# A change to a kernel

A Trainium2 kernel in raw Bass. Each change is traced through the code before it is run; then its result is given, and at the end why.

## The inputs

From the reference program:

~~~python
kernel_name = 'mk_vit_tower_d4_tok_img1024_r4_225faa'
~~~

The reference program's inputs, by name, type and shape:

~~~text
x: float32 [32, 3, 96, 96]
L0_tok_weight: float32 [256, 768]
L0_tok_class_token: float32 [1, 1, 256]
L0_tok_pos_embedding: float32 [1, 1, 256]
L0_attn_Wq: float32 [256, 256]
L0_attn_Wk: float32 [256, 256]
L0_attn_Wv: float32 [256, 256]
L0_attn_u: float32 [16, 16]
L0_attn_v: float32 [16, 16]
L0_attn_Wo: float32 [256, 256]
L0_attn_bo: float32 [256]
L0_ffn_w1: float32 [1024, 256]
L0_ffn_conv_w: float32 [1024, 1, 3]
L0_ffn_conv_b: float32 [1024]
L0_ffn_w2: float32 [256, 1024]
L1_attn_W1: float32 [256, 256]
L1_attn_b1: float32 [256]
L1_attn_W2: float32 [16, 256]
L1_attn_b2: float32 [16]
L1_attn_W3: float32 [16, 256]
L1_attn_b3: float32 [16]
L1_attn_A: float32 [256, 16]
L1_ffn_W1: float32 [4, 256, 1024]
L1_ffn_b1: float32 [4, 1024]
L1_ffn_W2: float32 [4, 1024, 256]
L1_ffn_b2: float32 [4, 256]
L1_ffn_Wu: float32 [256, 1]
L1_ffn_bu: float32 [1]
L2_attn_W_in: float32 [256, 1024]
L2_attn_conv_w: float32 [4, 1, 512]
L2_attn_conv_b: float32 [512]
L2_attn_W_x: float32 [512, 96]
L2_attn_W_dt: float32 [64, 512]
L2_attn_b_dt: float32 [512]
L2_attn_A_log: float32 [512, 16]
L2_attn_D: float32 [512]
L2_attn_W_out: float32 [512, 256]
L2_ffn_router_w: float32 [256, 16]
L2_ffn_gate_w: float32 [16, 256, 256]
L2_ffn_up_w: float32 [16, 256, 256]
L2_ffn_down_w: float32 [16, 256, 256]
L3_attn_w_ln1: float32 [256]
L3_attn_w_ln2: float32 [256]
L3_attn_W_qkvz: float32 [256, 3072]
L3_attn_W_ba: float32 [256, 16]
L3_attn_conv_w: float32 [2048, 4]
L3_attn_dt_bias: float32 [8]
L3_attn_A_log: float32 [8]
L3_attn_gate_norm_w: float32 [128]
L3_attn_W_out: float32 [1024, 256]
L3_attn_W_router: float32 [256, 8]
L3_attn_W_gate_e: float32 [8, 256, 128]
L3_attn_W_up_e: float32 [8, 256, 128]
L3_attn_W_down_e: float32 [8, 128, 256]
L3_ffn_w_ln1: float32 [256]
L3_ffn_Wq: float32 [256, 1024]
L3_ffn_Wkva: float32 [256, 64]
L3_ffn_Wkvb: float32 [32, 512]
L3_ffn_Wo: float32 [1024, 256]
L3_ffn_w_ln2: float32 [256]
L3_ffn_Wgate: float32 [256, 8]
L3_ffn_expert_bias: float32 [8]
L3_ffn_Wg: float32 [8, 256, 128]
L3_ffn_Wu: float32 [8, 256, 128]
L3_ffn_Wd: float32 [8, 128, 256]
L3_ffn_sWg: float32 [1, 256, 128]
L3_ffn_sWu: float32 [1, 256, 128]
L3_ffn_sWd: float32 [1, 128, 256]
~~~

## The kernel

This version passes the check below. Parts that the changes do not touch are left out, as marked.

~~~python
import math
from contextlib import ExitStack
import concourse.bass as bass
import numpy as np
from concourse import mybir
ALU = mybir.AluOpType
ACT = mybir.ActivationFunctionType
F32 = mybir.dt.float32
F32R = mybir.dt.float32r
BF16 = mybir.dt.bfloat16
U32 = mybir.dt.uint32
X = mybir.AxisListType.X
P = 128
B, S, D = 32, 37, 256
G = 3
TT = G * S
NT = 11
T = NT * TT
KC = D // P
NCH = 3
# ... lines 21 to 31 left out
def armed(nc, stack, names):
    made = {n: nc.alloc_semaphore(n) for n in names.split()}
    stack.callback(lambda: nc.clear_and_free_semaphores(list(made.values())))
    return made
# ... lines 36 to 38 left out
def bufs(nc, stack):
    def sb(name, shape, dt=F32):
        return stack.enter_context(nc.sbuf_tensor(name, shape, dt))
    def ps(name, shape, dt=F32):
        return stack.enter_context(nc.psum_tensor(name, shape, dt))
    return sb, ps
def chain(eng, sem, at=0):
    n = [0]
    def link(ins):
        n[0] += 1
        ins.then_inc(sem, 1)
        eng.wait_ge(sem, at + n[0] + 1)
    link.count = lambda: n[0]
    return link
def flat2(ap):
    return ap.rearrange("p a d -> p (a d)")
# ... lines 55 to 57 left out
    for _ in range(times):
        nc.tensor.matmul(out, ident[:, :], ident[:, :], start=True, stop=True)
def norm_transpose(nc, name, h, xT, ident, eps, center, w_dram=None, w_plus=0.0, x_tok=None, turn=True,
                   loads=(), ahead=(), arms=()):
    with ExitStack() as stack:
        sb, ps = bufs(nc, stack)
# ... lines 64 to 67 left out
        xn = x_tok if x_tok is not None else sb(f"{name}_xn", [TT, NT, D])
# ... lines 69 to 110 left out
                nc.vector.tensor_scalar(w[:, :], w[:, :], w_plus, None, ALU.add).then_inc(s["w_ready"], 1)
# ... lines 112 to 179 left out
        sb, ps = bufs(nc, stack)
        parts = [(0, 2), (2, 5), (5, 8), (8, NT)]
# ... lines 182 to 365 left out
        sb, ps = bufs(nc, stack)
# ... lines 367 to 747 left out
    SP = S + 2
    with ExitStack() as stack:
        sb, ps = bufs(nc, stack)
# ... lines 751 to 753 left out
        cw = sb("f_cw", [P, FC, 3])
# ... lines 755 to 984 left out
GROUPS = [(0, 4), (4, 8), (8, NT)]
# ... lines 986 to 993 left out
        sb, ps = bufs(nc, stack)
# ... lines 995 to 1001 left out
        small = norm_small(sb, "g")
        (w, bias, _), loads = linear(sb, "gp", d["g_w"], W, d["g_bias"])
# ... lines 1004 to 1092 left out
def fresh(nc, stack, names):
    made = {n: nc.alloc_semaphore(n) for n in names.split()}
    nc.all_engine_barrier()
    stack.callback(lambda: nc.clear_and_free_semaphores(list(made.values())))
    return made
HALVES = [(0, 6), (6, NT)]
ACT_TILES = (2, 5, 9)
def norm_dve(nc, dve, s, link, h, xn, small, eps, center, w=None, w_plus=0.0, scale=1.0):
    stats, mv, var, half, rstd, shift = small
    nc.vector.memset(half[:, :], -0.5)
    for a, b in HALVES:
        for t in range(a, b):
            last = nc.vector.bn_stats(stats[:, t, :], h[:, t, :])
        link(last)
        for t in range(a, b):
            last = nc.vector.bn_aggr(mv[:, t, :], stats[:, t, :])
        link(last)
        mean, v = (flat2(mv[:, a:b, k:k + 1]) for k in range(2))
        if center:
            ins = nc.vector.tensor_scalar(var[:, a:b], v, scale, eps, ALU.mult, ALU.add)
        else:
            link(nc.vector.tensor_tensor(shift[:, a:b], mean, mean, ALU.mult))
            ins = nc.vector.scalar_tensor_tensor(var[:, a:b], v, eps, shift[:, a:b], ALU.add, ALU.add)
        ins.then_inc(s["var"], 1)
    if w is not None:
        dve.wait_ge(s["w_loaded"], 16)
        nc.vector.tensor_scalar(w[:, :], w[:, :], w_plus, None, ALU.add).then_inc(s["w_ready"], 1)
        dve.wait_ge(s["w_ready"], 1)
    for n, (a, b) in enumerate(HALVES):
        dve.wait_ge(s["rstd"], n + 1)
        if center:
            nc.vector.scalar_tensor_tensor(shift[:, a:b], flat2(mv[:, a:b, 0:1]), -1.0, rstd[:, a:b], ALU.mult,
                                           ALU.mult).then_inc(s["shift"], 1)
        for t in range(a, b):
            if t in ACT_TILES:
                continue
            if center:
                ins = nc.vector.tensor_scalar(xn[:, t, :], h[:, t, :], mv[:, t, 0:1], rstd[:, t:t + 1],
                                              ALU.subtract, ALU.mult)
            else:
                ins = nc.vector.tensor_scalar(xn[:, t, :], h[:, t, :], rstd[:, t:t + 1], None, ALU.mult)
            ins.then_inc(s["x_dve"], 1)
def norm_pool(nc, pool, s, small):
    stats, mv, var, half, rstd, shift = small
    for n, (a, b) in enumerate(HALVES):
        pool.wait_ge(s["var"], n + 1)
        nc.gpsimd.tensor_tensor(rstd[:, a:b], var[:, a:b], half[:, a:b], ALU.pow).then_inc(s["rstd"], 1)
def norm_act(nc, act, s, h, xn, small, center):
    stats, mv, var, half, rstd, shift = small
    for t in ACT_TILES:
        n = sum(t >= b for _, b in HALVES)
        if center:
            act.wait_ge(s["shift"], n + 1)
            ins = nc.scalar.activation(xn[:, t, :], h[:, t, :], ACT.Identity, scale=rstd[:, t:t + 1],
                                       bias=shift[:, t:t + 1])
        else:
            act.wait_ge(s["rstd"], n + 1)
            ins = nc.scalar.activation(xn[:, t, :], h[:, t, :], ACT.Copy, scale=rstd[:, t:t + 1])
        ins.then_inc(s["x_act"], 1)
def norm_turn(nc, pe, s, xn, ident, at, filled=6):
    warm(nc, at(0, 0)[:, 0:P], ident, filled)
    pe.wait_ge(s["var"], 1)
    warm(nc, at(0, 0)[:, 0:P], ident, filled)
    for g, (a, b) in enumerate(GROUPS):
        for k in range(KC):
            for t in range(a, b):
                if k == 0:
                    before = sum(x < t for x in ACT_TILES)
                    if t in ACT_TILES:
                        pe.wait_ge(s["x_act"], before + 1)
                    else:
                        pe.wait_ge(s["x_dve"], t - before + 1)
                last = nc.tensor.transpose(at(g, k)[:, (t - a) * TT:(t - a + 1) * TT], xn[:, t, k * P:(k + 1) * P],
                                           ident[0:TT, 0:TT])
            last.then_inc(s["turned"], 1)
def norm_small(sb, name):
    return [sb(f"{name}_{n}", shape) for n, shape in (
        ("stats", [TT, NT, 6]), ("mv", [TT, NT, 2]), ("varb", [TT, NT]), ("halfb", [TT, NT]), ("rstdb", [TT, NT]),
        ("shiftb", [TT, NT]))]
NORM_SEMS = "v w_loaded w_ready var rstd shift x_dve x_act turned xt_dve xt_act"
def normed_experts(nc, name, h, acc, xT, ident, eps, center, w_norm, w_plus, w_dram, E, U, FC, gated, layer, extra,
# ... lines 1174 to 1189 left out
    with ExitStack() as stack:
        sb, ps = bufs(nc, stack)
# ... lines 1192 to 1198 left out
        xn = sb(f"{name}_xn", [TT, NT, D])
        small = norm_small(sb, name)
        wn = sb(f"{name}_wn", [P, KC]) if w_norm is not None else None
        xh, xl = (sb(f"{name}_x{i}b", [P, KC, T + 1], F32R) for i in "hl")
# ... lines 1203 to 1292 left out
        def _(pe):
# ... lines 1294 to 1305 left out
            def up(i, u, g, first=False):
                lo, hi = GROUPS[g]
                N = (hi - lo) * TT
# ... lines 1309 to 1376 left out
        def _(act):
# ... lines 1378 to 1385 left out
            def main(i, u, m):
                g, f = divmod(m, FC)
                lo, hi = GROUPS[g]
                N = (hi - lo) * TT
# ... lines 1390 to 1451 left out
        def _(dve):
# ... lines 1453 to 1456 left out
            def turn_copy(g):
                a, b = GROUPS[g]
                dve.wait_ge(n["turned"], KC * g + 1)
                nc.vector.tensor_scalar(xT[:, 0, a * TT:b * TT], turned(g, 0)[:, 0:(b - a) * TT],
                                        wn[:, 0:1] if wn is not None else 1.0, None, ALU.mult
                                        ).then_inc(n["xt_dve"], 1)
            def x_low(g):
                a, b = GROUPS[g]
                end = b * TT + (b == NT)
                for k in (1, 0):
                    dve.wait_ge(n["xh"], KC * g + (2 if k == 0 else 1))
                    nc.vector.tensor_tensor(xl[:, k, a * TT:end], xT[:, k, a * TT:end],
                                            xh[:, k, a * TT:end].bitcast(F32), ALU.subtract).then_inc(n["xl"], 1)
# ... lines 1470 to 1553 left out
            def unit(i, u, g, before):
                lo, hi = GROUPS[g]
                N = (hi - lo) * TT
# ... lines 1557 to 1598 left out
def turned_experts(nc, d, h, xT, ident, w0, w0_in):
# ... lines 1600 to 1609 left out
    with ExitStack() as stack:
        sb, ps = bufs(nc, stack)
# ... lines 1612 to 1615 left out
        xn = room[0:TT, :].rearrange("p (t d) -> p t d", d=D)
        u, a = room[:, 0:TV], room[:, TV:2 * TV]
        small = norm_small(sb, "e")
        xh, xl = (sb(f"e_x{i}b", [P, KC, T + 1], F32R) for i in "hl")
# ... lines 1620 to 1733 left out
        def _(act):
# ... lines 1735 to 1752 left out
            def main(m):
                e, g = units[m // FC]
                N = COLS[g][1] - COLS[g][0]
# ... lines 1756 to 1760 left out
            def high(m):
                N = hid(m).stop - hid(m).start
# ... lines 1763 to 1779 left out
        def _(dve):
            link = chain(dve, n["v"], -1)
            norm_dve(nc, dve, n, link, h, xn, small, 1e-5, True)
            def turn_copy(g):
                lo, hi = COLS[g]
                dve.wait_ge(n["turned"], KC * g + 1)
                nc.vector.tensor_scalar(xT[:, 0, lo:hi], turned(g, 0)[:, 0:hi - lo], 1.0, None, ALU.mult
                                        ).then_inc(n["xt_dve"], 1)
            def x_low(g):
                lo, hi = COLS[g]
                for k in (1, 0):
                    dve.wait_ge(n["xh"], KC * g + (2 if k == 0 else 1))
                    nc.vector.tensor_tensor(xl[:, k, lo:hi], turned(g, k)[:, 0:hi - lo],
                                            xh[:, k, lo:hi].bitcast(F32), ALU.subtract).then_inc(n["xl"], 1)
# ... lines 1794 to 1801 left out
            def gates(e, lo, hi, steps):
                wide = [P, (hi - lo) // S, S]
                over, part = (rank[:, i, e:e + 1, :].broadcast_to(wide) for i in range(2))
# ... lines 1805 to 1824 left out
            def low(m):
                N = hid(m).stop - hid(m).start
# ... lines 1827 to 1857 left out
        sb, ps = bufs(nc, stack)
# ... lines 1859 to 1875 left out
def stage_scan(nc, d, h, xT, ident):
    DI, R, N, K = 512, 64, 16, 4
    C = DI // P
    SP = S + K - 1
    NB = (B + 1) // NCH
    with ExitStack() as stack:
        sb, ps = bufs(nc, stack)
# ... lines 1883 to 1898 left out
        with ExitStack() as inner:
# ... lines 1900 to 1903 left out
            cw = sb2("s_cw", [P, C, K])
# ... lines 1905 to 1907 left out
            small = norm_small(sb2, "sn")
# ... lines 1909 to 1911 left out
            xn = e[0:TT, :, :].rearrange("p t x -> p (t x)")[:, 0:NT * D].rearrange("p (t x) -> p t x", x=D)
            acc = [one[:, :, :].rearrange("p t x -> p (t x)")[:, k * T:(k + 1) * T].rearrange("p (b j) -> p b j", j=S)
                   for k in range(2)]
            pp = ps2("s_ppb", [P, 8, BANK])
# ... lines 1916 to 2081 left out
            def _(dve):
# ... lines 2083 to 2090 left out
                for c in range(C):
                    dve.wait_ge(sg["tap0"], c + 1)
                    for k in range(1, K):
                        ins = nc.vector.scalar_tensor_tensor(acc[c % 2], xp[c % 2][:, :, k:k + S], cw[:, c, k:k + 1],
# ... lines 2095 to 2113 left out
        with ExitStack() as inner:
# ... lines 2115 to 2155 left out
            def _(act):
                act.wait_ge(s["c_zero"], 2)
                for k, (u, n) in enumerate(at):
# ... lines 2159 to 2161 left out
                    for c in range(HC):
                        last = nc.scalar.activation(da[k % 2][:, c * CH:(c + 1) * CH], delta[:, t, c0 + c, :], ACT.Exp,
                                                    scale=a[:, n, c0 + c:c0 + c + 1])
# ... lines 2165 to 2283 left out
def router(sb, name, w_dram, bias_dram, iota_dram, E):
    layer, loads = linear(sb, name, w_dram, E, bias_dram)
# ... lines 2286 to 2293 left out
def capacity_experts(nc, d, x, xT, layer, tables, w, w_in, w_dram, h, ident):
# ... lines 2295 to 2298 left out
    CW = J * PASS
    RB, XB, LEAD = len(w), 4, 4
    w_r, bias_r, _ = layer
    iota, base, sel, ranks, token = tables
    with ExitStack() as stack:
        sb, ps = bufs(nc, stack)
# ... lines 2305 to 2331 left out
        xh = [sb(f"me_xh{b}", [P, KC, CW], F32R) for b in range(2)]
        xl = [sb(f"me_xl{b}", [P, KC, CW], F32R) for b in range(2)]
# ... lines 2334 to 2342 left out
        turned = [pu[0][:, 0, :], pu[0][:, 1, :], pu[1][:, 0, :]]
# ... lines 2344 to 2430 left out
        def _(pe):
# ... lines 2432 to 2458 left out
            def turn(e):
# ... lines 2460 to 2512 left out
        def _(dve):
# ... lines 2514 to 2521 left out
            nc.vector.tensor_tensor(p[:, :, :], logits[:, :, :], mx[:, :].unsqueeze(2).broadcast_to(wide),
                                    ALU.subtract).then_inc(s["mt_max"], 1)
# ... lines 2524 to 2574 left out
            def low_x(e):
                dve.wait_ge(s["me_xh"], e + 2)
                nc.vector.tensor_tensor(xl[e % 2][:, :, :], pt[:, :, 0:CW], xh[e % 2][:, :, :].bitcast(F32),
                                        ALU.subtract).then_inc(s["me_xl"], 1)
# ... lines 2579 to 2583 left out
            def low(e, f):
                n = F * e + f
                dve.wait_ge(s["me_high"], n + 2)
                nc.vector.tensor_tensor(hl[e % 2][:, f, :], sg[n % 4][:, :], hh[e % 2][:, f, :].bitcast(F32),
                                        ALU.subtract).then_inc(s["me_low"], 1)
# ... lines 2589 to 2622 left out
def stage_moe2(nc, d, h, xT, ident):
    E, RB = 16, 8
    with ExitStack() as stack:
        sb, _ = bufs(nc, stack)
        layer, loads = linear(sb, "mp", d["m_router"], E, d["m_zero"])
# ... lines 2628 to 2632 left out
        loads += [(iota[:, :], d["m_iota"]), (base[:, :], d["m_base"]), (sel[:, :], d["m_sel"]),
                  (ranks[:, :], d["m_ranks"]), (token[:, :], d["m_token"])]
        w = [sb(f"m_wb{b}", [P, 3 * KC * 2 * P]) for b in range(RB)]
        s = sems(nc, stack, " ".join(f"m_w_in{b}" for b in range(RB)))
        w_in = [s[f"m_w_in{b}"] for b in range(RB)]
        x = sb("m_x", [TT, NT, D])
        norm_transpose(nc, "mn", h, xT, ident, 1e-5, True, x_tok=x, loads=loads,
                       ahead=[(w[b][:, :], d["m_w"][b], w_in[b]) for b in range(4)])
# ... lines 2641 to 2648 left out
    o["m_ranks"] = rep(np.arange(1, CAP + 1, dtype=f))
    o["m_token"] = (np.arange(TT)[:, None] + TT * np.arange(NT)[None, :]).astype(f)
    o["m_w"] = np.concatenate([up_cols(i[f"L2_ffn_{n}_w"]) for n in ("gate", "up", "down")], 2)
# ... lines 2652 to 2658 stand in the diff
    SP = S + K - 1
    PAD = T // NCH // S * SP
    W2 = HK * TT
    with ExitStack() as stack:
        sb, ps = bufs(nc, stack)
        mix = sb("d_mix", [P, CV, T])
        bk = sb("d_bk", [TT, NT, 2, HV])
        g = sb("d_g", [TT, NT, HV])
        ss = sb("d_ss", [TT, NT, 2 * HK])
        half = sb("d_half", [TT, HV])
        rq = sb("d_rq", [TT, NT, HK])
        m = sb("da_masks", [TT, 2, TT])
        gw = sb("do_gw", [P, 1])
        AM, TR, ZR = 4, 4, 3
        late = armed(nc, stack, LATE + " ".join([""] + [f"da_out{r}" for r in range(AM)]
                                                + [f"do_z_io{r}" for r in range(ZR)] + [f"do_t{i}" for i in range(NT)]))
        a_dram = nc.dram_tensor("d_a", (B + 1, HV, S, S), F32, kind="Internal").ap()
        t_dram = nc.dram_tensor("d_t", (B + 1, HV, S, S), F32, kind="Internal").ap()
        b_dram = nc.dram_tensor("d_b", (2, B + 1, HV, S), F32, kind="Internal").ap()
# ... lines 2678 to 2684 stand in the diff
            FROM, PER, KEYS = 3, 7, 10
            (w_ba, b_ba, _), loads = linear(sb2, "dp", d["d_w_ba"], 2 * HV, d["d_b_ba"])
# ... lines 2687 to 2700 stand in the diff
            ln = sb2("dc_lnb", [TT, NT, HV])
            uu = sb2("dc_u", [TT, NT, HV])
# ... lines 2703 to 2725 stand in the diff
                            w_hi, w_lo = wh[u][:, k * P:(k + 1) * P], wl[u][:, k * P:(k + 1) * P]
                            x_hi, x_lo = flat2(xh[:, k, one, :]), flat2(xl[:, k, one, :])
                            nc.tensor.matmul(dst, w_lo, x_hi, start=(k == 0), stop=False)
                            nc.tensor.matmul(dst, w_hi, x_lo, start=False, stop=False)
                            last = nc.tensor.matmul(dst, w_hi, x_hi, start=False, stop=(k == KC - 1))
                        last.then_inc(s["dc_mm"], 1)
# ... lines 2732 to 2753 stand in the diff
                        if 0 <= n < NQ * NT:
                            square_sum(n)
            @block.scalar
            def _(act):
# ... lines 2758 to 2803 stand in the diff
                    if 0 <= c - 2 < NQ:
                        squares(c - 2)
# ... lines 2806 to 2838 stand in the diff
                    link(nc.vector.scalar_tensor_tensor(ln[:, :, :], ba[:, :, HV:], 0.0, ln[:, :, :], ALU.max, ALU.add))
# ... lines 2840 to 2852 stand in the diff
                for c in range(CV):
                    taps(c)
# ... lines 2855 to 2871 stand in the diff
            s = late
            pT = sb2("d_pT", [TT, NT, HV, TT])
# ... lines 2874 to 2881 left out
            W = HV * TT
            gm = [heads_view(first, u * W, TT) for u in range(2)]
            ex = [heads_view(first, (2 + u) * W, TT) for u in range(2)]
            rm = [first[0:TT, 4 * W + u * W2:4 * W + (u + 1) * W2].rearrange("p (c x) -> p c x", c=HK) for u in range(2)]
# ... lines 2886 to 2890 left out
            second = mix[:, 0:NQ, :].rearrange("p c t -> p (c t)")
            tr = [heads_view(second, r * W, TT) for r in range(TR)]
            vb, ub, sq, core = (heads_view(second, TR * W + n * HV * DK, DK) for n in range(4))
# ... lines 2894 to 2898 left out
            block = inner.enter_context(nc.Block())
            wide = [TT, HV, TT]
            deep = [TT, HV, DK]
            split = [x[0:B].rearrange("b h i j -> (b h) (i j)").rearrange("(g p) n -> g p n", g=2)
# ... lines 2903 to 2908 left out
            def _(sp):
                def store_a(i):
                    sp.wait_ge(s["da_kept"], i + 2)
                    for q in range(G):
                        at = slice(q * S, (q + 1) * S)
                        for lo, hi in ((0, 32), (32, S)):
                            sp.dma_start(a_dram[i * G + q, :, lo:hi, :].rearrange("h j i -> j h i"),
                                         am[i % AM][q * S + lo:q * S + hi, :, at]).then_inc(s[f"da_out{i % AM}"], 16)
                def load_a(n, tiles):
                    for r in range(AM):
                        sp.wait_ge(s[f"da_out{r}"], uses(r, AM, tiles) * G * 2 * 16 + 1)
                    sp.dma_start(aT[n][:, :, :].rearrange("p j i -> p (j i)"), split[0][n]).then_inc(s[f"di_a{n}"], 16)
# ... lines 2921 to 2930 left out
                def store_t(n):
                    sp.wait_ge(s["di_done"], n + 2)
                    sp.dma_start(split[1][n], tT[n][:, :, :].rearrange("p i j -> p (i j)")).then_inc(s[f"di_out{n}"], 16)
# ... lines 2934 to 2984 left out
            def _(pool):
                for i in range(NT):
# ... lines 2987 to 2993 left out
                    nc.gpsimd.tensor_tensor(rm[u], ss[:, i, 0:HK].unsqueeze(2).broadcast_to([TT, HK, TT]),
                                            m[:, 0:1, :].broadcast_to([TT, HK, TT]), ALU.mult).then_inc(s["da_rm"], 1)
# ... lines 2996 to 3002 left out
                nc.gpsimd.tensor_tensor(ss[:, :, HK:], ss[:, :, HK:],
                                        half[:, 0:HK].unsqueeze(1).broadcast_to([TT, NT, HK]), ALU.pow).then_inc(s["do_rq"], 1)
                pool.wait_ge(s["do_rq"], 2)
                nc.gpsimd.tensor_scalar(rq[:, :, :], ss[:, :, HK:], DK ** -0.5, None, ALU.mult).then_inc(s["do_rq"], 1)
                pool.wait_ge(s["do_rq"], 3)
                nc.gpsimd.tensor_tensor(ss[:, :, HK:], rq[:, :, :], rq[:, :, :], ALU.mult).then_inc(s["do_rq"], 1)
                for i in range(NT):
                    pool.wait_ge(s["do_ms"], i + 2)
                    nc.gpsimd.tensor_tensor(ms[:, :], ms[:, :], half[:, :], ALU.pow).then_inc(s["do_pow"], 1)
# ... lines 3012 to 3016 left out
            def _(pe):
# ... lines 3018 to 3056 left out
                def updates(i):
                    pe.wait_ge(s["do_vb"], i + 2)
                    pe.wait_ge(s[f"do_t{i}"], G * 2 * 16 + 1)
# ... lines 3060 to 3120 left out
            def _(act):
# ... lines 3122 to 3153 left out
                for n in range(NCH):
                    act.wait_ge(s["da_bt_mm"], n + 2)
                    lo, hi = GROUPS[n]
                    src = pd[1][0:2 * HV, n, 0:(hi - lo) * TT] if n < 2 else pk[1][0:2 * HV, 0, 0:(hi - lo) * TT]
# ... lines 3158 to 3180 left out
            def _(dve):
# ... lines 3182 to 3256 left out
                def squared(i):
# ... lines 3258 to 3271 left out
                BETWEEN = {21: (squared, 0), 23: (scaled, 0), 25: (squared, 1), 27: (scaled, 1), 29: (squared, 2),
                           31: (scaled, 2), 33: (squared, 3), 35: (scaled, 3)}
                for i in inverse(1):
                    if i in BETWEEN:
                        part, tile = BETWEEN[i]
# ... lines 3277 to 3282 left out
def stage_moe3(nc, d, h, xT, ident, acc):
    with ExitStack() as stack:
        sb, ps = bufs(nc, stack)
        E = 8
        layer, iota, loads = router(sb, "dr", d["d_router"], d["m_zero"][:, 0:E], d["m_iota"][:, 0:E], E)
        normed_experts(nc, "de", h, acc, xT, ident, 1e-6, False, d["d_ln2"], 1.0, d["d_w_e"], E, E, 1, True, layer,
                       iota, loads)
# ... lines 3290 to 3308 left out
def latent_attention(nc, d, h, r, xT, ident):
    H, HD, LAT = 16, 64, 32
    C = H * HD // P
# ... lines 3312 to 3314 left out
    E1, E2 = 1e-5, 1e-5
    RING = 3
    JOBS = C + 1
    with ExitStack() as stack:
        sb, ps = bufs(nc, stack)
# ... lines 3320 to 3331 left out
        with ExitStack() as inner:
            sb2, ps2 = bufs(nc, inner)
            xn = sb2("lp_xn", [TT, NT, D])
            small = norm_small(sb2, "lp")
            mean = small[1]
            one = [sb2(f"lp_one{k}", [TT, NT]) for k in range(3)]
            wn = sb2("lp_wn", [P, KC])
# ... lines 3339 to 3375 left out
                nc.gpsimd.tensor_tensor(one[1][:, :], one[0][:, :], small[3][:, :], ALU.pow).then_inc(n["one_rstd"], 1)
# ... lines 3377 to 3418 left out
            def _(act):
# ... lines 3420 to 3429 left out
                for g, (a, b) in enumerate(GROUPS):
                    act.wait_ge(n["turned"], KC * (g + 1))
                    nc.scalar.activation(xT[:, 1, a * TT:b * TT], pt[:, KC * g + 1, 0:(b - a) * TT], ACT.Copy,
                                         scale=wn[:, 1:2]).then_inc(n["xt_act"], 1)
                def raws(j):
# ... lines 3435 to 3437 left out
                    src = pt[:, j % 2 * NCH:(j % 2 + 1) * NCH, :]
# ... lines 3439 to 3463 left out
            def _(dve):
                link = chain(dve, n["v"], -1)
                norm_dve(nc, dve, n, link, h, xn, small, E1 * E2, True, wn, 0.0, 1.0 + E2)
                for g, (a, b) in enumerate(GROUPS):
                    dve.wait_ge(n["turned"], KC * g + 1)
                    nc.vector.tensor_scalar(xT[:, 0, a * TT:b * TT], pt[:, KC * g, 0:(b - a) * TT], wn[:, 0:1], None,
                                            ALU.mult).then_inc(n["xt_dve"], 1)
                nc.vector.tensor_scalar(one[0][:, :], flat2(mean[:, :, 1:2]), 1.0, E1, ALU.mult, ALU.add
                                        ).then_inc(n["one_var"], 1)
                dve.wait_ge(n["one_rstd"], 1)
# ... lines 3474 to 3493 left out
        with ExitStack() as inner:
            sb2, ps2 = bufs(nc, inner)
            U = B // 4
            NG = 3
# ... lines 3498 to 3511 left out
            def _(pe):
# ... lines 3513 to 3524 left out
                def turn(b):
# ... lines 3526 to 3529 left out
                    for g in range(NG):
                        src = e[:, u % 2, i * NG + g, :, :].rearrange("p a j -> p (a j)")[:, 0:HD + S]
                        last = nc.tensor.transpose(psT[0:HD + S, b % 2, g * TT:(g + 1) * TT], src, ident[0:TT, 0:TT])
                    last.then_inc(s["turned"], 1)
                def mix(b):
# ... lines 3535 to 3544 left out
                    last.then_inc(s["mix"], 1)
                def project(t):
                    R = seqs(t) * S
# ... lines 3548 to 3569 left out
            def _(act):
                def exps(u):
# ... lines 3572 to 3576 left out
                    nc.scalar.activation(e[:, u % 2, :, :, 0:S].rearrange("p x a j -> p (x a) j"),
                                         m[:, u % 2, :, :, :].rearrange("p x a j -> p (x a) j"), ACT.Exp,
                                         scale=HD ** -0.5).then_inc(s["exp"], 1)
                def weights(b):
                    act.wait_ge(s["turned"], b + 1)
                    if b >= 2:
                        act.wait_ge(s["mix"], b - 1)
                    nc.scalar.activation(pT[:, b % 2, :], psT[0:HD + S, b % 2, 0:NG * TT], ACT.Copy
                                         ).then_inc(s["pT"], 1)
                def mixed(t):
                    k = seqs(t)
                    act.wait_ge(s["mix"], t * G + k)
# ... lines 3589 to 3608 left out
            def _(dve):
                link = chain(dve, s["v"], -1)
                def softmax(u):
# ... lines 3612 to 3623 left out
                    nc.vector.tensor_tensor(flat, flat, top.unsqueeze(2).broadcast_to([TT, 8 * NG, S]), ALU.subtract
# ... lines 3625 to 3633 left out
                def add(t):
                    R = seqs(t) * S
# ... lines 3636 to 3641 left out
                for b in range(B):
                    if b % 4 == 0 and b // 4 + 2 < U:
                        softmax(b // 4 + 2)
                    if b % G == G - 1 and b >= 2 * G - 1:
                        add(b // G - 1)
                    if b % 4 == 3 and b // 4 + 2 < U:
                        normed(b // 4 + 2)
                for t in range((B - 1) // G - 1, NT):
                    add(t)
def stage_moe4(nc, d, h, xT, ident, acc):
    with ExitStack() as stack:
        sb, ps = bufs(nc, stack)
        E = 8
        layer, iota, loads = router(sb, "lr", d["l_router"], d["l_bias"], d["m_iota"][:, 0:E], E)
        normed_experts(nc, "le", h, acc, xT, ident, 1e-5, False, d["l_ln2"], 0.0, d["l_w_e"], E + 1, E + 1, 1, True,
                       layer, iota, loads)
def stage_l7(nc, d, h, xT, ident):
    with ExitStack() as stack:
        sb, _ = bufs(nc, stack)
# ... lines 3661 to 3663 left out
def layout_mla(i, o):
# ... lines 3665 to 3688 left out
    o["l_neg"] = np.where(np.arange(S)[None, :] <= pos[:, None], 0, -1e30).astype(f)
    o["l_router"] = cols(i["L3_ffn_Wgate"], KC)
    o["l_bias"] = rep(i["L3_ffn_expert_bias"])
# ... lines 3692 to 3709 stand in the diff
    return a.reshape(k, -1, a.shape[1]).transpose(1, 0, 2)
def rep(a, n=TT):
    return np.broadcast_to(a.reshape(1, -1), (n, a.size))
def tiles(a):
    return a.reshape(NT, TT, -1).transpose(1, 0, 2)
def layout(i):
# ... lines 3716 to 3720 left out
    first = np.zeros((G, S, D), f)
# ... lines 3722 to 3728 left out
def build(nc, d, out, stages=None, h0=None):
    with ExitStack() as stack:
        sb, _ = bufs(nc, stack)
        h = sb("h", [TT, NT, D])
        xT = sb("xT", [P, KC, T + 1])
        ident = sb("ident", [P, P])
        d["xs"] = nc.dram_tensor("m_xs", (T, D), F32, kind="Internal").ap()
        d["ys"] = nc.dram_tensor("m_ys", (16 * SLOTS, D), F32, kind="Internal").ap()
        with ExitStack() as s0:
# ... lines 3738 to 3752 left out
        for n, stage in enumerate(STAGES):
            if stages is None or n in stages:
                stage(nc, d, h, xT, ident)
        with ExitStack() as s1:
# ... lines 3757 to 3781 left out
~~~

## The check

Each version is built for the chip and then run in the instruction-level simulator with its race detector on. The run must end, and the outputs must be finite and agree with the reference within bounds. A version can fail by a data race, a semaphore race, a deadlock, NaN or inf, wrong values, a read of memory that it has not written, or a refusal by the build. The simulator fills memory that was never written with NaN and refuses most reads of bytes that still belong to an earlier tile. The race detector takes semaphore waits and drains, with what follows from them, as order. Queue order serves between TensorE's matmuls and transposes, except in the row-tile case below; on another engine it does not order a compute instruction's write after an earlier compute instruction's read, whatever the distance. It also counts as data races, when nothing orders them, two engines on one PSUM bank and 32-partition quadrant, reads included; two matmuls from different row tiles of one tiling mode into one bank and quadrant; and two Pool instructions in which different Q7 cores both read or both write the same 16 partitions, the cores being counted from each operand's start partition. A wait on an engine's compute instruction covers its earlier compute instructions. Most reads of SBUF or PSUM bytes last written under another tensor's name are refused, padding included.

## Change 1, to the kernel above

~~~diff
--- before.py
+++ after.py
@@ -2652,7 +2652,7 @@
 LATE = ("da_gm da_rm da_dec_mm da_kk_mm da_exp da_mask da_kept da_p da_bt_mm da_bt da_b_out di_b_in di_a0 di_a1 "
         "di_zero di_v di_done di_out0 di_out1 do_wz_in do_wo_in do_wo do_v_mm do_vb do_u_mm do_u do_o_mm do_z_mm do_z "
         "do_sq do_ms do_r do_g do_core do_c_mm do_c do_out_mm do_h do_v do_pow do_clear do_rq")
-def stage_delta(nc, d, h, xT, ident):
+def stage_delta(nc, d, x, h, xT, ident):
     HK, HV, DK, K = 4, 8, 128, 4
     CV = 2 * HK + HV
     NQ = 2 * HK
@@ -2678,7 +2678,8 @@
         z_dram = nc.dram_tensor("d_z", (NT, TT, HV * DK), F32, kind="Internal").ap()
         with ExitStack() as inner:
             sb2, ps2 = bufs(nc, inner)
-            s = armed(nc, inner, "dc_in dc_edge dc_xh dc_xl dc_hi dc_lo dc_mm dc_tap dc_v dc_taps dc_done dc_sq dc_ba_mm "
+            s = fresh(nc, inner, " ".join(f"dn_{k}" for k in NORM_SEMS.split()) + " dc_loaded dc_one_var dc_one_rstd "
+                                "dc_in dc_edge dc_xh dc_xl dc_hi dc_lo dc_mm dc_tap dc_v dc_taps dc_done dc_sq dc_ba_mm "
                                 "dc_ba dc_ss_mm dc_ss dc_half dc_r dc_rest dc_beta dc_e dc_ln dc_al dc_w0 dc_w1")
             SQ = 6
             ORDER = list(range(HK, NQ)) + list(range(HK)) + list(range(NQ, CV))
@@ -2687,14 +2688,19 @@
             w = [sb2(f"dc_wb{u}", [P, KC * P]) for u in range(2)]
             cw = sb2("dc_cw", [P, CV, K])
             al = sb2("dc_alb", [TT, HV])
-            norm_transpose(nc, "dn", h, xT, ident, 1e-6, False, w_dram=d["d_ln1"], w_plus=1.0, loads=loads, arms=[s],
-                           ahead=[(w[u][:, :], d["d_w_qkv"][ORDER[u]], s[f"dc_w{u}"]) for u in range(2)]
-                           + [(m[:, :, :], d["d_masks"], s["dc_in"]), (gw[:, :], d["d_gw"], s["dc_in"]), (cw[:, :, :], d["d_cw"], s["dc_in"]), (al[:, :], d["d_a_log"], s["dc_in"])])
+            nm = {k: s[f"dn_{k}"] for k in NORM_SEMS.split()}
+            small = norm_small(sb2, "dn")
+            mean = small[1]
+            one_var = sb2("dc_one_varb", [TT, NT])
+            one_rstd = sb2("dc_one_rstdb", [TT, NT])
+            wn = sb2("dn_wnb", [P, KC])
             wh = [sb2(f"dc_wh{u}", [P, KC * P], F32R) for u in range(2)]
             wl = [sb2(f"dc_wl{u}", [P, KC * P], F32R) for u in range(2)]
             xh, xl = (sb2(f"dc_x{n}", [P, KC, B + 1, SP], F32R) for n in "hl")
             acc = [sb2(f"dc_acc{u}", [P, NCH, PAD]) for u in range(2)]
-            sq = [sb2(f"dc_sq{u}", [P, T]) for u in range(SQ)]
+            squared = sb2("dc_sqb", [P, SQ, T])
+            sq = [squared[:, u, :] for u in range(SQ)]
+            xn = squared[0:TT, :, :].rearrange("p u t -> p (u t)")[:, 0:NT * D].rearrange("p (t n) -> p t n", n=D)
             ones = sb2("dc_ones", [P, 1])
             ba = sb2("dc_bab", [TT, NT, 2 * HV])
             e = sb2("dc_eb", [TT, NT, HV])
@@ -2703,23 +2709,33 @@
             pp = [ps2(f"dc_pp{u}", [P, NCH, BANK]) for u in range(2)]
             pq = ps2("dc_pq", [P, BANK])
             pb = ps2("dc_pb", [P, BANK])
+            E1, E2 = 1e-5, 1e-6
             block = inner.enter_context(nc.Block())
             sequences = xT[:, :, 0:T].rearrange("p k (b j) -> p k b j", j=S)
             RUN = PAD - K + 1
             sums = [p[0:TT, 0:HK * NT].rearrange("p (c t) -> p t c", t=NT) for p in (pq, pb)]
             @block.sync
             def _(sp):
+                sp.dma_start(wn[:, :], d["d_ln1"]).then_inc(nm["w_loaded"], 16)
+                for dst, src in loads:
+                    sp.dma_start(dst, src).then_inc(s["dc_loaded"], 16)
+                for u in range(2):
+                    sp.dma_start(w[u][:, :], d["d_w_qkv"][ORDER[u]]).then_inc(s[f"dc_w{u}"], 16)
+                for dst, src in ((cw[:, :, :], "d_cw"), (al[:, :], "d_a_log"), (m[:, :, :], "d_masks"), (gw[:, :], "d_gw")):
+                    sp.dma_start(dst, d[src]).then_inc(s["dc_in"], 16)
                 for c in range(2, CV):
-                    sp.wait_ge(s["dc_lo"], c)
+                    sp.wait_ge(s["dc_lo"], c - 1)
                     sp.dma_start(w[c % 2][:, :], d["d_w_qkv"][ORDER[c]]).then_inc(s[f"dc_w{c % 2}"], 16)
             @block.tensor
             def _(pe):
                 def project(c):
                     u = c % 2
-                    pe.wait_ge(s["dc_lo"], c + 2)
+                    pe.wait_ge(s["dc_lo"], c + 1)
                     if c >= 2:
-                        pe.wait_ge(s["dc_taps"], c)
+                        pe.wait_ge(s["dc_taps"], c - 1)
                     for t in range(NCH):
+                        if c == 0:
+                            pe.wait_ge(s["dc_xl"], KC * (t + 1))
                         dst = pp[u][:, t, 0:PAD]
                         one = slice(t * (PAD // SP), (t + 1) * (PAD // SP))
                         for k in range(KC):
@@ -2732,22 +2748,26 @@
                 def square_sum(n):
                     c, t = divmod(n, NT)
                     if t == 0:
-                        pe.wait_ge(s["dc_sq"], c + 2)
+                        pe.wait_ge(s["dc_sq"], c + 1)
                     if n == HK * NT:
-                        pe.wait_ge(s["dc_ba"], 2)
+                        pe.wait_ge(s["dc_ba"], 1)
                     at = c % HK * NT + t
-                    ins = nc.tensor.matmul((pq if c < HK else pb)[0:TT, at:at + 1], sq[c % SQ][:, t * TT:(t + 1) * TT],
+                    ins = nc.tensor.matmul((pq if c < HK else pb)[0:TT, at:at + 1], squared[:, c % SQ, t * TT:(t + 1) * TT],
                                            ones[:, :], start=True, stop=True)
                     if t == NT - 1:
                         ins.then_inc(s["dc_ss_mm"], 1)
-                for t in range(NT):
-                    for k in range(KC):
-                        last = nc.tensor.matmul(pb[0:TT, t * 2 * HV:(t + 1) * 2 * HV], xT[:, k, t * TT:(t + 1) * TT],
-                                                w_ba[:, k, :], start=(k == 0), stop=(k == KC - 1))
+                norm_turn(nc, pe, nm, xn, ident, lambda g, k: pp[k][:, g, :])
+                pe.wait_ge(s["dc_loaded"], 16 * len(loads))
+                for g, (lo, hi) in enumerate(GROUPS):
+                    pe.wait_ge(nm["xt_dve"], g + 1)
+                    pe.wait_ge(nm["xt_act"], g + 1)
+                    for t in range(lo, hi):
+                        for k in range(KC):
+                            last = nc.tensor.matmul(pb[0:TT, t * 2 * HV:(t + 1) * 2 * HV], xT[:, k, t * TT:(t + 1) * TT],
+                                                    w_ba[:, k, :], start=(k == 0), stop=(k == KC - 1))
                 last.then_inc(s["dc_ba_mm"], 1)
-                pe.wait_ge(s["dc_edge"], 3)
-                pe.wait_ge(s["dc_xl"], KC + 1)
-                pe.wait_ge(s["dc_half"], 2)
+                pe.wait_ge(s["dc_edge"], 2)
+                pe.wait_ge(s["dc_half"], 1)
                 for c in range(CV):
                     project(c)
                     for n in range((c - FROM) * PER, (c - FROM + 1) * PER):
@@ -2758,46 +2778,54 @@
                 def high_weights(c):
                     u = c % 2
                     if c >= 2:
-                        act.wait_ge(s["dc_mm"], NCH * (c - 1) + 1)
-                    act.wait_ge(s[f"dc_w{u}"], (c // 2 + 1) * 16 + 1)
+                        act.wait_ge(s["dc_mm"], NCH * (c - 1))
+                    act.wait_ge(s[f"dc_w{u}"], (c // 2 + 1) * 16)
                     nc.scalar.activation(wh[u][:, :], w[u][:, :], ACT.Copy).then_inc(s["dc_hi"], 1)
                 def first_tap(c):
                     u = c % 2
                     if c >= 2:
-                        act.wait_ge(s["dc_done"], c)
+                        act.wait_ge(s["dc_done"], c - 1)
                     for t in range(NCH):
-                        act.wait_ge(s["dc_mm"], NCH * c + t + 2)
+                        act.wait_ge(s["dc_mm"], NCH * c + t + 1)
                         nc.scalar.activation(acc[u][:, t, 0:RUN], pp[u][:, t, 0:RUN], ACT.Copy, scale=cw[:, ORDER[c], 0:1]
                                              ).then_inc(s["dc_tap"], 1)
                 def silu(c):
-                    act.wait_ge(s["dc_taps"], c + 2)
+                    act.wait_ge(s["dc_taps"], c + 1)
                     own = acc[c % 2][:, :, :].rearrange("p t (b j) -> p (t b) j", j=SP)[:, :, 0:S]
                     nc.scalar.activation(mix[:, ORDER[c], :].rearrange("p (b j) -> p b j", j=S), own, ACT.Silu
                                          ).then_inc(s["dc_done"], 1)
                 def squares(c):
-                    act.wait_ge(s["dc_done"], c + 2)
+                    act.wait_ge(s["dc_done"], c + 1)
                     if c >= SQ:
-                        act.wait_ge(s["dc_ss_mm"], c - SQ + 2)
-                    nc.scalar.activation(sq[c % SQ][:, :], mix[:, ORDER[c], :], ACT.Square).then_inc(s["dc_sq"], 1)
+                        act.wait_ge(s["dc_ss_mm"], c - SQ + 1)
+                    nc.scalar.activation(sq[c % SQ], mix[:, ORDER[c], :], ACT.Square).then_inc(s["dc_sq"], 1)
                 def decay_terms():
                     nc.scalar.activation(al[:, :], al[:, :], ACT.Exp).then_inc(s["dc_al"], 1)
-                    act.wait_ge(s["dc_ba"], 2)
+                    act.wait_ge(s["dc_ba"], 1)
                     nc.scalar.activation(e[:, :, :], ba[:, :, HV:], ACT.Abs).then_inc(s["dc_e"], 1)
+                    act.wait_ge(s["dc_e"], 1)
+                    nc.scalar.activation(e[:, :, :], e[:, :, :], ACT.Exp, scale=-1.0).then_inc(s["dc_e"], 1)
                     act.wait_ge(s["dc_e"], 2)
-                    nc.scalar.activation(e[:, :, :], e[:, :, :], ACT.Exp, scale=-1.0).then_inc(s["dc_e"], 1)
-                    act.wait_ge(s["dc_e"], 3)
                     nc.scalar.activation(ln[:, :, :], e[:, :, :], ACT.Ln, bias=1.0).then_inc(s["dc_ln"], 1)
                     nc.scalar.activation(bk[:, :, 1, :], ba[:, :, 0:HV], ACT.Sigmoid).then_inc(s["dc_beta"], 1)
-                for k in range(KC):
-                    nc.scalar.activation(xh[:, k, :, K - 1:SP], sequences[:, k, :, :], ACT.Copy).then_inc(s["dc_xh"], 1)
+                norm_act(nc, act, nm, x, xn, small, True)
                 high_weights(0)
+                act.wait_ge(nm["w_ready"], 1)
+                for g, (lo, hi) in enumerate(GROUPS):
+                    act.wait_ge(nm["turned"], KC * (g + 1))
+                    nc.scalar.activation(xT[:, 1, lo * TT:hi * TT], pp[1][:, g, 0:(hi - lo) * TT], ACT.Copy,
+                                         scale=wn[:, 1:2]).then_inc(nm["xt_act"], 1)
+                    for k in (1, 0):
+                        act.wait_ge(nm["xt_act"] if k else nm["xt_dve"], g + 1)
+                        nc.scalar.activation(xh[:, k, lo * G:hi * G, K - 1:SP], sequences[:, k, lo * G:hi * G, :], ACT.Copy
+                                             ).then_inc(s["dc_xh"], 1)
                 high_weights(1)
-                act.wait_ge(s["dc_in"], 65)
+                act.wait_ge(s["dc_in"], 64)
                 for c in range(CV):
                     first_tap(c)
                     if c + 2 < CV:
                         high_weights(c + 2)
-                    if c == 1:
+                    if c == 0:
                         decay_terms()
                     if c:
                         silu(c - 1)
@@ -2806,33 +2834,41 @@
                 silu(CV - 1)
             @block.gpsimd
             def _(pool):
-                for x in (xh, xl):
-                    nc.gpsimd.memset(x[:, :, :, 0:K - 1].bitcast(F32), 0.0).then_inc(s["dc_edge"], 1)
+                for xx in (xh, xl):
+                    nc.gpsimd.memset(xx[:, :, :, 0:K - 1].bitcast(F32), 0.0).then_inc(s["dc_edge"], 1)
+                norm_pool(nc, pool, nm, small)
+                pool.wait_ge(s["dc_one_var"], 1)
+                nc.gpsimd.tensor_tensor(one_rstd[:, :], one_var[:, :], small[3][:, :], ALU.pow).then_inc(s["dc_one_rstd"], 1)
                 for c in range(CV):
                     u = c % 2
-                    pool.wait_ge(s["dc_hi"], c + 2)
+                    pool.wait_ge(s["dc_hi"], c + 1)
                     nc.gpsimd.tensor_tensor(wl[u][:, :], w[u][:, :], wh[u][:, :].bitcast(F32), ALU.subtract
                                             ).then_inc(s["dc_lo"], 1)
+                    if c == 1:
+                        pool.wait_ge(s["dc_one_rstd"], 1)
+                    if 2 <= c < 2 + NT:
+                        nc.gpsimd.tensor_scalar(h[:, c - 2, :], x[:, c - 2, :], mean[:, c - 2, 0:1],
+                                                one_rstd[:, c - 2:c - 1], ALU.subtract, ALU.mult)
                     k = c - KEYS - 1
                     if 0 <= k < HK:
-                        pool.wait_ge(s["dc_ss"], 2)
+                        pool.wait_ge(s["dc_ss"], 1)
                         one = ss[:, :, k:k + 1]
                         nc.gpsimd.tensor_tensor(one, one, half[:, 0:1].unsqueeze(1).broadcast_to([TT, NT, 1]), ALU.pow).then_inc(s["dc_r"], 1)
                 arm(nc, late)
             @block.vector
             def _(dve):
-                link = chain(dve, s["dc_v"])
+                link = chain(dve, s["dc_v"], -1)
                 def taps(c):
                     u = c % 2
-                    dve.wait_ge(s["dc_tap"], NCH * (c + 1) + 1)
+                    dve.wait_ge(s["dc_tap"], NCH * (c + 1))
                     for k in range(1, K):
                         one = acc[u][:, :, 0:RUN]
                         ins = nc.vector.scalar_tensor_tensor(one, pp[u][:, :, k:k + RUN], cw[:, ORDER[c], k:k + 1], one,
                                                              ALU.mult, ALU.add)
                         link(ins) if k < K - 1 else ins.then_inc(s["dc_taps"], 1)
                 def decay():
-                    dve.wait_ge(s["dc_ln"], 2)
-                    dve.wait_ge(s["dc_al"], 2)
+                    dve.wait_ge(s["dc_ln"], 1)
+                    dve.wait_ge(s["dc_al"], 1)
                     link(nc.vector.tensor_scalar(uu[:, :, :], e[:, :, :], 1.0, None, ALU.add))
                     link(nc.vector.scalar_tensor_tensor(uu[:, :, :], uu[:, :, :], -1.0, e[:, :, :], ALU.add, ALU.subtract))
                     link(nc.vector.tensor_tensor(ln[:, :, :], ln[:, :, :], uu[:, :, :], ALU.subtract))
@@ -2840,13 +2876,30 @@
                     link(nc.vector.tensor_tensor(g[:, :, :], ln[:, :, :],
                                                  al[:, :].unsqueeze(1).broadcast_to([TT, NT, HV]), ALU.mult))
                     link(nc.vector.tensor_scalar(g[:, :, :], g[:, :, :], -1.0, None, ALU.mult))
-                for k in range(KC):
-                    dve.wait_ge(s["dc_xh"], k + 2)
-                    nc.vector.tensor_tensor(xl[:, k, :, K - 1:SP], sequences[:, k, :, :],
-                                            xh[:, k, :, K - 1:SP].bitcast(F32), ALU.subtract).then_inc(s["dc_xl"], 1)
+                norm_dve(nc, dve, nm, link, x, xn, small, E1 * E2, True, wn, 1.0, 1.0 + E2)
                 nc.vector.memset(half[:, :], -0.5)
                 nc.vector.memset(ones[:, :], 1.0).then_inc(s["dc_half"], 1)
-                dve.wait_ge(s["dc_ba_mm"], 2)
+                def turn_copy(g):
+                    lo, hi = GROUPS[g]
+                    dve.wait_ge(nm["turned"], KC * g + 1)
+                    nc.vector.tensor_scalar(xT[:, 0, lo * TT:hi * TT], pp[0][:, g, 0:(hi - lo) * TT], wn[:, 0:1], None,
+                                            ALU.mult).then_inc(nm["xt_dve"], 1)
+                def x_low(g):
+                    lo, hi = GROUPS[g]
+                    for k in (1, 0):
+                        dve.wait_ge(s["dc_xh"], KC * g + (1 if k else 2))
+                        nc.vector.tensor_tensor(xl[:, k, lo * G:hi * G, K - 1:SP], sequences[:, k, lo * G:hi * G, :],
+                                                xh[:, k, lo * G:hi * G, K - 1:SP].bitcast(F32), ALU.subtract
+                                                ).then_inc(s["dc_xl"], 1)
+                turn_copy(0)
+                turn_copy(1)
+                x_low(0)
+                turn_copy(2)
+                x_low(1)
+                x_low(2)
+                nc.vector.tensor_scalar(one_var[:, :], flat2(mean[:, :, 1:2]), 1.0, E1, ALU.mult, ALU.add
+                                        ).then_inc(s["dc_one_var"], 1)
+                dve.wait_ge(s["dc_ba_mm"], 1)
                 nc.vector.tensor_tensor(ba[:, :, :], pb[0:TT, 0:NT * 2 * HV].rearrange("p (t n) -> p t n", n=2 * HV),
                                         b_ba[:, :].unsqueeze(1).broadcast_to([TT, NT, 2 * HV]), ALU.add
                                         ).then_inc(s["dc_ba"], 1)
@@ -2855,17 +2908,17 @@
                     if c == 3:
                         decay()
                     if c == KEYS:
-                        dve.wait_ge(s["dc_ss_mm"], HK + 1)
+                        dve.wait_ge(s["dc_ss_mm"], HK)
                         nc.vector.tensor_scalar(ss[:, :, 0:HK], sums[0], 1e-6, None, ALU.add
                                                 ).then_inc(s["dc_ss"], 1)
                     if c == CV - 2:
-                        dve.wait_ge(s["dc_r"], HK + 1)
-                        dve.wait_ge(s["dc_beta"], 2)
+                        dve.wait_ge(s["dc_r"], HK)
+                        dve.wait_ge(s["dc_beta"], 1)
                         two = bk[:, :, 0, :].rearrange("p t (c r) -> p t c r", r=2)
                         link(nc.vector.tensor_tensor(two, bk[:, :, 1, :].rearrange("p t (c r) -> p t c r", r=2),
                                                      ss[:, :, 0:HK].unsqueeze(3).broadcast_to([TT, NT, HK, 2]), ALU.mult))
                         link(nc.vector.tensor_scalar(bk[:, :, 0, :], bk[:, :, 0, :], -1.0, None, ALU.mult))
-                dve.wait_ge(s["dc_ss_mm"], NQ + 1)
+                dve.wait_ge(s["dc_ss_mm"], NQ)
                 nc.vector.tensor_scalar(ss[:, :, HK:], sums[1], 1e-6, None, ALU.add).then_inc(s["dc_rest"], 1)
         with ExitStack() as inner:
             sb2, ps2 = bufs(nc, inner)
@@ -3692,18 +3745,14 @@
     routed = np.concatenate([up_cols(i[f"L3_ffn_{n}"]) for n in ("Wg", "Wu", "Wd")], 2)
     shared = np.concatenate([up_cols(i[f"L3_ffn_s{n}"]) for n in ("Wg", "Wu", "Wd")], 2)
     o["l_w_e"] = np.concatenate([shared, routed], 0)
-def on_normed(name, *parts):
-    def stage(nc, d, h, xT, ident):
-        with ExitStack() as stack:
-            sb, _ = bufs(nc, stack)
-            r = sb(f"{name}_r", [TT, NT, D])
-            norm_transpose(nc, f"{name}_ln", h, xT, ident, 1e-5, True, x_tok=r, turn=False)
-            for part in parts[:-1]:
-                part(nc, d, r, xT, ident)
-            parts[-1](nc, d, r, xT, ident, h)
-    return stage
+def stage_l6(nc, d, h, xT, ident):
+    with ExitStack() as stack:
+        sb, _ = bufs(nc, stack)
+        r = sb("l6_r", [TT, NT, D])
+        stage_delta(nc, d, h, r, xT, ident)
+        stage_moe3(nc, d, r, xT, ident, h)
 STAGES = [lambda nc, d, h, xT, ident: stage_tok(nc, d, h, ident), stage_attn0, stage_ffn0, stage_l1,
-          stage_scan, stage_moe2, on_normed("l6", stage_delta, stage_moe3),
+          stage_scan, stage_moe2, stage_l6,
           stage_l7]
 LAYOUTS = [layout_attn0, layout_ffn0, layout_l1, layout_scan, layout_moe2, layout_delta, layout_mla]
 def cols(a, k):
~~~

### Trace

1. The hunks in order.
 - Signature: `stage_delta` takes `x` (input) and `h` (output, the tensor `l6_r`).
 - Semaphores: the `dc_*` set moves from `armed` to `fresh`, gaining `dn_*`, `dc_loaded`, `dc_one_var`, `dc_one_rstd`.
 - Buffers: the `norm_transpose` call goes. `small`, `one_var`, `one_rstd`, `wn` come; the six `sq` tensors become `squared`, with `xn` aliased on it.
 - sync: loads of `wn`, `loads`, `w`, and the four `dc_in` tensors.
 - PE: `norm_turn` into `pp[k][:, g, :]`, grouped `w_ba` matmuls, per-third wait on `dc_xl`.
 - ACT: `norm_act`, half of the turn copies, `xh` by group, `decay_terms` at c=0.
 - Pool: `norm_pool`, `one_rstd`, eleven writes of `h`.
 - DVE: `norm_dve`, turn copies, `x_low`, `one_var`; the counts lose the extra one, and those on `dc_xh` are also recounted by group.
 - `on_normed` becomes `stage_l6`.

2. Is the fused formula right? With r=(x-m)/sqrt(v+E1), the mean square of r is v/(v+E1). The RMS norm gives (x-m)/sqrt(v+E2(v+E1)) = (x-m)/sqrt(v(1+E2)+E1E2). The call passes eps `E1 * E2` and scale `1.0 + E2`, with E1=1e-5 and E2=1e-6, the old two epsilons. `w_plus` is 1.0 as before. `one_var` = v+E1, and its power -0.5 gives the `r` scale. The values agree.

3. Did any armed count survive? `chain(dve, s["dc_v"], -1)` waits on n after n increments. sync waits `dc_lo >= c - 1`: at c=2 that is 1, low weights of channel 0 done; at c=15 it is 14, channel 13 done. `project(c)` waits `dc_lo >= c+1` and `dc_taps >= c-1`, so channel c-2 is tapped. `high_weights(2)` waits `dc_mm >= 3` and `dc_w0 >= 32`. `first_tap(15)` waits `dc_mm` 46, 47, 48, of 48 produced. `squares(6)` waits `dc_ss_mm >= 1`. `dc_edge` 2, `dc_half` 1, `dc_ss` 1, `dc_r` 4, `dc_beta` 1, `dc_ln` 1, `dc_al` 1, `dc_e` 1 then 2: each equals the increments needed. The last wait is `dc_ss_mm >= 8`. None is left one too high.

4. DMA semaphores. `dc_in` takes 4×16=64, and ACT waits for exactly 64, the full count. `dc_loaded` is waited at `16 * len(loads)`, again the whole. A second load on `dc_w0` is issued only after `dc_lo >= 1`, behind `dc_hi`, behind the wait for 16, so two loads never share the count in flight. The Trainium skill's page on DMA says that only a full count means landed data; these waits meet that.

5. `xn` on `squared`. One row holds 6×1221=7326 floats and `xn` needs 11×256=2816, so it is in bounds. Can `squares(0)` overwrite `xn` before PE has read it? ACT waits `turned >= 6` in group 2 before its main loop, and PE had waited on `x_dve` and `x_act` for every tile. That orders both the reads and the earlier DVE writes. All six `sq` slices are written in full before `square_sum` reads them, after `dc_sq >= c+1`. Same tensor name throughout.

6. PSUM. `pp` takes 3+3 banks, `pq` and `pb` one each: eight. A group is at most 4×111=444 columns, below 512. For group g, DVE reads `pp[0]` bank g after `turned >= 2g+1`, while PE may be writing `pp[1]` bank g: another bank. ACT reads `pp[1]` bank g after 2(g+1), when PE writes group g+1. Before `project(0)` PE has waited `xt_dve >= 3` and `xt_act >= 3`, so every turned bank has been read. `pb`: DVE reads it after `dc_ba_mm`; PE writes it again at n=44 after `dc_ba >= 1`. `pq` is complete at `dc_ss_mm >= 4`, and PE is then on `pb`. No collision.

7. Split of `xh`, `xl`. A third of the matmul takes 440/40=11 sequences; groups end at sequences 12, 24, 33. t=0 reads 0..10 and needs group 0, `dc_xl >= 2`. t=1 reads 11..21, within 24, `dc_xl >= 4`. t=2 reads 22..32, `dc_xl >= 6`. Does x_low see its operands? For k=1 it waits `dc_xh >= 2g+1`, and ACT produced that after `xt_act >= g+1`. For k=0 it waits 2g+2, which ACT produced after `xt_dve >= g+1`, so even DVE's own `xT[:, 0]` write is ordered through ACT. The edges come from Pool, covered by `dc_edge >= 2`.

8. Does a cycle form? Pool holds low weights of channel 0 behind `dc_one_var`. DVE gives that after `x_low(2)`, which needs `dc_xh` 6. ACT gives that after `high_weights(0)` (a DMA only), `w_ready`, `turned` 6, and `xt_dve` 3. DVE order is copy 0, copy 1, low 0, copy 2, low 1, low 2; low 0 needs ACT's group 0, which needs only copy 0. PE's turns need only norm outputs. `norm_dve` needs `rstd` from Pool, whose only earlier work is memsets. No link leads back to `dc_lo`. With `decay_terms` at c=0, ACT waits `dc_ba`, which DVE issues before its tap loop after `dc_ba_mm`; PE increments that before project(0). Closed.

9. Moved terms. At c=0 `ba` is complete by `dc_ba`, and `al` by `dc_in` 64. `decay()` at DVE c=3 waits on `dc_ln` and `dc_al`. The in-place `e` has its waits.

10. Pool's `h` writes. c=2..12 gives tiles 0..10, all NT. The scalars `mean[:, c-2, 0:1]` and `one_rstd[:, c-2:c-1]` are fp32 [TT,1] in SBUF, with no PSUM operand. `one_rstd` was written by Pool itself: does another core read stale bytes? `pool.wait_ge(s["dc_one_rstd"], 1)` at c=1 precedes the first use. All operands start at partition 0, so cores keep to their own partitions. These writes carry no increment, but the `dc_lo` increments of channels 3 to 13 follow them on Pool, and the final one is waited for by PE at `project(13)`. The next readers of `h` are in the following block. `small[3]` is memset by DVE before `var`, which Pool waited on.

11. `x` as a name. Pool's old loop variable is now `xx`, so the parameter stays reachable. `squared` is reused later as a function inside another `_(dve)`; it is local there. Who reads column T of `xT`? This stage stops at `0:T`; the writer for `normed_experts` is in left-out lines, and `xT` is one tensor from `build`.

12. Space. Persistent: 11264 (h) + 9776 (xT) + 512 + 11264 (r) + 78144 (mix) + about 2.5 KB is about 113.5 KB. Inner: 29304 (squared) + 21120 (xh, xl) + 10560 (acc) + about 9 KB is about 70 KB. Near 184 KB against the roughly 208 KiB in the Trainium skill's page on SBUF. It fits.

13. `stage_l6` calls delta with (h, r); it calls moe3 with (r, ..., h), as `on_normed` did. Here `h` is only read by delta before moe3 writes it.

14. No fault was found. The riskiest new access is the reuse of `squared` after `xn`, closed by `act.wait_ge(nm["turned"], KC * (g + 1))`; next comes `project(0)` on partly filled `xl`, closed by `pe.wait_ge(s["dc_xl"], KC * (t + 1))`. What remains is left-out setup such as semaphore totals. The version is expected to pass.

Verdict before the run: it passes the check (chance of passing: 87 in 100).

### Result

The version passed the check. It also gave the right result on a Trainium2 chip.

## Why change 1 passed

A near version deadlocked:

~~~text
DeadlockException: Deadlock detected!
simulate(): machine quiescent with 61 timeline(s) still parked — deadlock:
  core 0 I-10834: parked on SemWait { wait: SyncWait { sync_type: semaphore, id: 179, ant_name: Some("dc_lo"), wait_mode: sem_ge_imm, wait_value: Some(1), wait_reg: None }, receive_overhead_ns: 0 }
  core 0 I-10870: parked on SemWait { wait: SyncWait { sync_type: semaphore, id: 163, ant_name: Some("dn_var"), wait_mode: sem_ge_imm, wait_value: Some(1), wait_reg: None }, receive_overhead_ns: 29 }
[cut]
~~~

From that version to this one:

~~~diff
--- before.py
+++ after.py
@@ -2858,5 +2858,5 @@
             @block.vector
             def _(dve):
-                link = chain(dve, s["dc_v"])
+                link = chain(dve, s["dc_v"], -1)
                 def taps(c):
                     u = c % 2
~~~

The easiest place to break is the start value of the semaphores. Change 1 moves the `dc_*` set from `armed` to `fresh`, and the printed waits on it drop the extra one (those on `dc_xl` and `dc_xh` are also recounted by group), because nothing in the block adds the extra count. `chain` has its own offset: `eng.wait_ge(sem, at + n[0] + 1)`. With `at=-1` the first link waits for 1, which its own instruction gives. With the default 0 it waits for 2 after one increment.

The near version has that default. `norm_dve` calls `link(last)` after the first `bn_stats` group, before `ins.then_inc(s["var"], 1)`. The Vector queue therefore stops there and `dn_var` stays at 0. The message shows a wait for `dn_var` at 1, either that of `norm_pool` or the one in `norm_turn`; the printed part names no engine. It also shows `dc_lo` waited at 1, likely the sync queue's `sp.wait_ge(s["dc_lo"], c - 1)` at c=2. Pool raises `dc_lo` only after `norm_pool`, so that wait follows from the first.

In the kernel before the change the default served `armed` semaphores, whose waits all stood one higher. The rule comes from the code: offset and start value must agree. The message bears it out.

The trace in hindsight. The forecast was right. Step 3 decided it: `chain(dve, s["dc_v"], -1)` waits on n after n increments, and the other printed waits drop the extra one with it. Step 8 adds that no cycle runs through `dc_lo`. 

Step 3 rested on the set from `fresh` starting at zero. That the armed set started one higher is read from the old wait values, since the body of `arm` is left out. Step 12 used an estimate for the small tensors, and step 11 left the writer of column T of `xT` to lines not printed. The pass settles both, as far as the check goes, and shows that the unprinted lines hold no count that hangs.

To carry over. When a semaphore set moves from an armed start to a fresh one, recount every wait on it, including those a helper such as `chain` computes from a default offset, and begin with the first one that the engine meets.
